# Two-layer attention network with routed experts and a dense expert mixture

A Trainium2 kernel in raw Bass, and a series of changes to it. Each change is traced through the code, then its result is given.

The kernel runs through setup and phases A to D, each phase a hardware loop on every engine that takes part: A brings in input windows, B does attention and routing and scatters token rows to `slot_x`, C runs 64 experts two to a round, and D gathers `slot_y`, does causal attention and mixes 16 experts. PE multiplies into eight PSUM banks, ACT and DVE evacuate and transform, Pool computes reciprocal roots and issues indirect DMAs, and SP issues the plain loads. SBUF buffers are fixed, and `arena` is reused between phases C and D. All order across engines, and within DVE and Pool where a result is used again, comes from `Signal` semaphores: `hold` and `hold_apart` wait for `i * growth + base`, a running total over rounds and phases.

## The inputs

The reference program's inputs, by name, type and shape:

~~~text
x: float32 [16, 256, 64]
L0_tok_W: float32 [128, 320]
L0_tok_b: float32 [128]
L0_tok_gamma: float32 [128]
L0_tok_beta: float32 [128]
L0_attn_Wq: float32 [128, 128]
L0_attn_Wk: float32 [128, 128]
L0_attn_Wv: float32 [128, 128]
L0_attn_Wo: float32 [128, 128]
L0_attn_lq1: float32 [8]
L0_attn_lk1: float32 [8]
L0_attn_lq2: float32 [8]
L0_attn_lk2: float32 [8]
L0_attn_subln_w: float32 [16]
L0_attn_n1_w: float32 [128]
L0_attn_n1_b: float32 [128]
L0_attn_n2_w: float32 [128]
L0_attn_n2_b: float32 [128]
L0_attn_mln1_w: float32 [128]
L0_attn_mln1_b: float32 [128]
L0_attn_mW1: float32 [512, 128]
L0_attn_mb1: float32 [512]
L0_attn_mln2_w: float32 [512]
L0_attn_mln2_b: float32 [512]
L0_attn_mW2: float32 [128, 512]
L0_attn_mb2: float32 [128]
L0_ffn_ln1_g: float32 [128]
L0_ffn_ln1_b: float32 [128]
L0_ffn_wq: float32 [128, 128]
L0_ffn_wk: float32 [128, 128]
L0_ffn_wv: float32 [128, 128]
L0_ffn_wo: float32 [128, 128]
L0_ffn_ln2_g: float32 [128]
L0_ffn_ln2_b: float32 [128]
L0_ffn_wr: float32 [128, 64]
L0_ffn_w1: float32 [64, 128, 512]
L0_ffn_b1: float32 [64, 512]
L0_ffn_w2: float32 [64, 512, 128]
L0_ffn_b2: float32 [64, 128]
L1_attn_Wl: float32 [16, 128, 128]
L1_attn_bl: float32 [16, 128]
L1_attn_Wq: float32 [16, 128, 32]
L1_attn_Wk: float32 [16, 128, 32]
L1_attn_Wv: float32 [16, 128, 32]
L1_attn_Wo: float32 [128, 512]
L1_attn_bo: float32 [128]
L1_ffn_gate_w: float32 [128, 16]
L1_ffn_gate_b: float32 [16]
L1_ffn_w1: float32 [16, 128, 256]
L1_ffn_b1: float32 [16, 256]
L1_ffn_w2: float32 [16, 256, 128]
L1_ffn_b2: float32 [16, 128]
L1_ffn_gamma: float32 [16, 128]
L1_ffn_beta: float32 [16, 128]
~~~

## The kernel

This version passes the check below. Parts that the changes do not touch are left out, as marked.

~~~python
import numpy as np
import concourse.bass as bass
from concourse import mybir
from contextlib import ExitStack
F32 = mybir.dt.float32
BF16 = mybir.dt.bfloat16
U32 = mybir.dt.uint32
I32 = mybir.dt.int32
ALU = mybir.AluOpType
ACT = mybir.ActivationFunctionType
AX = mybir.AxisListType
P = 128
BATCH, FRAMES, CH = 16, 256, 64
CONTEXT = 5
SEQ = FRAMES - (CONTEXT - 1)
WIN = CONTEXT * CH
D = 128
TOK = SEQ // 2
TILES = 4
PAIR = TILES * TOK
ROUNDS = BATCH // 2
N_TOKENS = BATCH * SEQ
EPS = 1e-5
H0, HD0 = 16, 8
V0, VD0 = 8, 16
LAMBDA_INIT = 0.8 - 0.6 * float(np.exp(-0.3 * 0))
MLP = 512
H1, HD1 = 8, 16
E0, F0 = 64, 512
TOP = 2
CAP = 2 * (N_TOKENS * TOP // E0)
H2, HD2 = 16, 32
E1, F1 = 16, 256
EXPERTS_A_ROUND = 2
C_ROUNDS = E0 // EXPERTS_A_ROUND
DROPPED = 1 << 15
MASKED = -1e30
NC_F = MLP // P
ZERO_ROWS = 16
assert CAP == SEQ and LAMBDA_INIT > 0
PHASE_ROUNDS = {"S": 1, "A": ROUNDS, "B": ROUNDS, "C": C_ROUNDS, "D": ROUNDS}
class Signal:
    def __init__(self, sem, growth):
        self.sem, self.growth, self.start = sem, growth, {}
        total = 0
        for phase, rounds in PHASE_ROUNDS.items():
            self.start[phase] = total
            total += rounds * growth.get(phase, 0)
    def value(self, phase, i, n):
        base = self.start[phase] + n
        return i * self.growth.get(phase, 0) + base
def build(nc, T, out):
    with ExitStack() as ctx:
        build_in(nc, T, out, ctx)
def build_in(nc, T, out, ctx):
    def sb(name, shape, dt=F32):
        return ctx.enter_context(nc.sbuf_tensor(name, shape, dt))
    def part(of, at, shape):
        size = int(np.prod(shape[1:]))
        ap = of[0:shape[0], at:at + size]
        if len(shape) == 2:
            return ap
        names = "abc"[:len(shape) - 1]
        return ap.rearrange(f"p ({' '.join(names)}) -> p {' '.join(names)}", **dict(zip(names, shape[1:])))
    def parts(of, at, *shapes):
        found = []
        for shape in shapes:
            found.append(part(of, at, shape))
            at += int(np.prod(shape[1:]))
        assert at <= of.shape[1], at
        return found
    def signal(name, **growth):
        return Signal(ctx.enter_context(nc.semaphore(name)), growth)
    slot_x = nc.dram_tensor("slot_x", [E0 * CAP, D], F32, kind="Internal").ap()
    slot_y = nc.dram_tensor("slot_y", [E0 * CAP, D], F32, kind="Internal").ap()
    psS = [ctx.enter_context(nc.psum_tensor(f"psS{j}", [P, 512], F32)) for j in range(4)]
    psT = [ctx.enter_context(nc.psum_tensor(f"psT{j}", [P, 512], F32)) for j in range(2)]
    psO = ctx.enter_context(nc.psum_tensor("psO", [P, 512], F32))
    psG = ctx.enter_context(nc.psum_tensor("psG", [P, 512], F32))
    psPV = [psO, psG]
    LATE = 7232
    arena = sb("arena", [P, LATE + 2 * E1 * D])
    y_all = sb("y_all", [P, E1 * F1])
    ident = sb("ident", [P, P])
    before = sb("before", [P, P])
    ones = sb("ones", [P, P])
    frac = sb("frac", [P, P])
    causal = sb("causal", [TOK, TOK])
    causal_h = sb("causal_h", [TOK, TOK], BF16)
    ident_h = sb("ident_h", [P, P], BF16)
    eps_t = sb("eps_t", [P, 32])
    mhalf = sb("mhalf", [P, 32])
    iota_i = sb("iota_i", [P, E0], I32)
    iota_f = sb("iota_f", [P, E0])
    colv = {n: sb("c_" + n, [P, 1]) for n in
            ("L0_tok_b", "L0_tok_gamma", "L0_tok_beta", "L0_attn_n1_w", "L0_attn_n1_b", "L0_attn_mln1_w",
# ... lines 97 to 149 left out
    gates_all = sb("gates_all", [TOK, ROUNDS * TILES * TOP])
    slots_all = sb("slots_all", [TOK, ROUNDS * TILES * TOP], U32)
    hT = sb("hT", [P, PAIR])
    h = sb("h", [TOK, TILES, D])
    u = sb("u", [TOK, TILES, D])
    n_ = sb("n_", [TOK, TILES, D])
    m_ = sb("m_", [TOK, TILES, D])
    h1 = sb("h1", [TOK, TILES, D])
    xT = sb("xT", [P, PAIR])
    qT = sb("qT", [P, 4, PAIR])
    kT = sb("kT", [P, 4, PAIR])
    big, sq = qT, kT
    v17 = sb("v17", [TOK, TILES, 8, 17])
    head_rows = sb("head_rows", [P, 4])
    k_head = [sb(f"k_head{j}", [P, SEQ]) for j in range(4)]
    nmax = sb("nmax", [TOK, 4, 2])
    prob = [sb(f"prob{j}", [TOK, 2, SEQ]) for j in range(2)]
    probT = [sb(f"probT{j}", [TOK, 2 * SEQ]) for j in range(2)]
    rden = sb("rden", [TOK, 2, 8])
    o_all = sb("o_all", [TOK, TILES, H2 * HD2])
    xw = o_all[:, :, 0:WIN]
# ... lines 171 to 196 left out
    slot_f = sb("slot_f", [TOK, TILES * TOP])
    drop_f = sb("drop_f", [TOK, TILES * TOP])
    slot_s = sb("slot_s", [TOK, TILES * TOP])
    slot_l = sb("slot_l", [TOK, TILES * TOP])
    slot_u = sb("slot_u", [TOK, TILES * TOP], U32)
    x2 = sb("x2", [TOK, TILES, D])
    in_flight = [parts(arena, s * LATE // 2, [P, F0], [P, NC_F, D], [1, D], [TOK, 2, D], [P, CAP], [P, NC_F, CAP], [TOK, 2, D])
                 for s in range(2)]
    we1, we2, be2, xe, xeT, he, ye = zip(*in_flight)
    v33, gy, hm0, hm1, nrm0, nrm1, nrg, acc = parts(
        arena, 0, [TOK, TILES, H2, HD2 + 1], [TOK, TILES * TOP, D], [P, 2, PAIR], [P, 2, PAIR], [TOK, TILES, D],
        [TOK, TILES, D], [TOK, TILES, D], [TOK, TILES, D])
    hm, nrm = (hm0, hm1), (nrm0, nrm1)
    slot_c = sb("slot_c", [TOK, TILES * TOP], U32)
    gate_c = sb("gate_c", [TOK, TILES * TOP])
    hot1 = sb("hot1", [TOK, TILES, TOP, E1])
    comb2 = sb("comb2", [TOK, TILES, TOP, E1])
    comb = sb("comb", [TOK, TILES, E1])
    combT = sb("combT", [E1, PAIR])
    s16 = sb("s16", [TOK, TILES, E1])
    e_st = [sb(f"e_st{s}", [TOK, TILES, 6]) for s in range(2)]
    e_mv = [sb(f"e_mv{s}", [TOK, TILES, 2]) for s in range(2)]
    e_e = sb("e_e", [TOK, TILES])
    e_r = sb("e_r", [TOK, TILES])
    e_s = [sb(f"e_s{s}", [TOK, TILES]) for s in range(2)]
    LN_B, LN_D = 7, 2
    FM_B, FM_D = 6, 2
    HEADS_B, HEADS_D = 2 * (H0 + H1), 2 * H2
# ... lines 225 to 255 left out
    q_ready = signal("q_ready", B=4 + 2, D=4)
    k_psum = signal("k_psum", B=4 + 2, D=4)
    k_ready = signal("k_ready", B=4 + 2, D=4)
    v_psum = signal("v_psum", B=2, D=4)
    v_ready = signal("v_ready", B=2, D=4)
    scored = signal("scored", B=HEADS_B, D=HEADS_D)
    k_masked = signal("k_masked", B=HEADS_B, D=HEADS_D)
    maxed = signal("maxed", B=HEADS_B, D=HEADS_D)
    probs = signal("probs", B=HEADS_B, D=HEADS_D)
    turned = signal("turned", B=HEADS_B, D=HEADS_D)
    taken = [signal(f"taken{j}", B=HEADS_B // 2, D=HEADS_D // 2) for j in range(2)]
    mixed = signal("mixed", B=HEADS_B, D=HEADS_D)
    recip = signal("recip", B=HEADS_B // 4, D=HEADS_D // 4)
    normed = signal("normed", B=HEADS_B // 4, D=HEADS_D // 4)
    chain = signal("chain", B=29, D=14)
    diff_ms = signal("diff_ms", B=1)
    diff_e = signal("diff_e", B=1)
# ... lines 273 to 290 left out
    N = EXPERTS_A_ROUND
# ... lines 292 to 315 left out
    me_r = signal("me_r", D=E1)
    me_scale = signal("me_scale", D=E1)
    me_norm = signal("me_norm", D=E1)
    me_g = signal("me_g", D=E1)
    me_acc = signal("me_acc", D=E1)
    stored = signal("stored", D=16)
    due = {}
    def hold(eng, sig, phase, i, n):
        eng.wait_ge(sig.sem, sig.value(phase, i, n))
    def hold_apart(eng, sig, phase, i, n):
        name = str(eng.engine)
        if name not in due:
            due[name] = eng.alloc_register(f"due_{len(due)}")
        eng.reg_mov(due[name], sig.value(phase, i, n))
        eng.wait_ge(ready.sem, 1)
        eng.wait_ge(sig.sem, due[name])
    def bc(ap, axis, shape):
        return ap.unsqueeze(axis).broadcast_to(shape)
    tile = lambda t: slice(t * TOK, (t + 1) * TOK)
    def column(name):
        return T[name].rearrange("(p o) -> p o", o=1)
    loads = [(nat_tok[:, :], T["L0_tok_W"])]
# ... lines 338 to 362 left out
    ]
    def heads(ap, n, hd):
        return ap.rearrange("p (n d) -> p n d", d=hd)
    turns = [(nat_tok[:, 0:128], w_tok[:, 0, :], None), (nat_tok[:, 128:256], w_tok[:, 1, :], None),
# ... lines 367 to 378 left out
    RING = 4
    N_TURNS = len(turns)
# ... lines 381 to 383 left out
    def take_turned(eng, copy, phase, i, off, m, causal_):
        hold(eng, turned, phase, i, off + m + 1)
        if m >= 2:
            hold(eng, mixed, phase, i, off + m - 1)
        if causal_:
            copy(eng, probT[m % 2][:, 0:SEQ], psT[m % 2][0:TOK, 0:SEQ])
            copy(eng, probT[m % 2][:, SEQ + TOK:2 * SEQ], psT[m % 2][0:TOK, SEQ + TOK:2 * SEQ]).then_inc(taken[m % 2].sem, 1)
        else:
            copy(eng, probT[m % 2][:, :], psT[m % 2][0:TOK, 0:2 * SEQ]).then_inc(taken[m % 2].sem, 1)
    def gates(dve, v, phase, i, link):
        hold(dve, top_exp, phase, i, 1)
        link(phase, i, v.tensor_scalar(den[:, :], ex[:, :], 1.0, None, ALU.add))
        link(phase, i, v.reciprocal(gate[:, :, 0], den[:, :]))
        link(phase, i, v.tensor_tensor(gate[:, :, 1], ex[:, :], gate[:, :, 0], ALU.mult))
    CONSTS = 3 + 3 + 6 + 1 + 4 + 1
    CLEARS = E0 * CAP // (126 * ZERO_ROWS)
    block = ctx.enter_context(nc.Block())
    @block.sync
    def _(sp):
        for dst, src in loads:
            sp.dma_start(dst, src, allow_slow_non_contiguous=True).then_inc(loaded.sem, 16)
        sp.wait_ge(const_made.sem, CONSTS)
        rows = slot_x.rearrange("(n p r) d -> n p (r d)", p=126, r=ZERO_ROWS)
        for n in range(rows.shape[0]):
            sp.dma_start(rows[n], zero_t[:, :]).then_inc(cleared.sem, 16)
        with sp.Fori(0, ROUNDS) as i:
            hold_apart(sp, win_psum, "A", i, 0)
            for b in range(2):
                for half in range(2):
                    src = bass.AP(T["x"].tensor, (i * 2 + b) * (FRAMES * CH) + half * TOK * CH,
                                  [[CH, TOK], [1, WIN]])
                    sp.dma_start(xw[:, 2 * b + half, :], src).then_inc(win_in.sem, 16)
        sp.wait_ge(scattered.sem, scattered.value("C", 0, 0))
        sp.wait_ge(round_done.sem, round_done.value("C", 0, 0))
        for dst, src in expert_loads:
            sp.dma_start(dst, src, allow_slow_non_contiguous=True).then_inc(loaded_e.sem, 16)
        with sp.Fori(0, C_ROUNDS) as i:
            for s in range(2):
                e = i * 2 + s
                hold_apart(sp, ed_psum[s], "C", i, 0)
                sp.dma_start(xe[s][:, :, :], bass.AP(slot_x.tensor, e * (CAP * D), [[D, TOK], [TOK * D, 2], [1, D]])).then_inc(ew_in[s].sem, 16)
                sp.dma_start(we1[s][:, :], bass.AP(T["L0_ffn_w1"].tensor, e * (D * F0), [[F0, P], [1, F0]])).then_inc(ew_in[s].sem, 16)
                sp.dma_start(we2[s][:, :, :], bass.AP(T["L0_ffn_w2"].tensor, e * (D * F0), [[D, P], [P * D, NC_F], [1, D]])).then_inc(ew_in[s].sem, 16)
                sp.dma_start(be2[s][:, :], bass.AP(T["L0_ffn_b2"].tensor, e * D, [[D, 1], [1, D]])).then_inc(ew_in[s].sem, 16)
        with sp.Fori(0, ROUNDS) as i:
            hold_apart(sp, me_acc, "D", i, E1)
# ... lines 430 to 433 left out
    def _(pool):
# ... lines 435 to 452 left out
        for w in (wq0, wk0, wq1, wk1):
            g.memset(w[:, :, :], 0.0).then_inc(const_made.sem, 1)
        g.memset(v17[:, :, :, VD0:VD0 + 1], 1.0).then_inc(const_made.sem, 1)
        pool.wait_ge(bn_link.sem, 1)
        g.tensor_tensor(bn_e[:, :], bn_mv[:, 1:2], eps_t[:, 0:1], ALU.add).then_inc(bn_pool.sem, 1)
        pool.wait_ge(bn_pool.sem, 1)
        g.tensor_tensor(bn_r[:, :], bn_e[:, :], mhalf[:, 0:1], ALU.pow).then_inc(bn_pool.sem, 1)
        def rstd(phase, i, k, n, src, e_sig, mid, r_sig, dst, given):
            hold_apart(pool, given, phase, i, k + 1)
            g.tensor_tensor(mid, src, eps_t[0:TOK, 0:n], ALU.add).then_inc(e_sig.sem, 1)
            hold_apart(pool, e_sig, phase, i, k + 1)
            g.tensor_tensor(dst, mid, mhalf[0:TOK, 0:n], ALU.pow).then_inc(r_sig.sem, 1)
        def norm(phase, i, k):
            rstd(phase, i, k, TILES, ln_mv[:, :, 1], ln_eps, ln_e[:, :], ln_rstd, ln_r[:, :], ln_aggr)
        with pool.Fori(0, ROUNDS) as i:
            norm("B", i, 0)
            norm("B", i, 1)
            rstd("B", i, 0, TILES * V0, ms1[:, :], diff_e, ms2[:, :], diff_r, ms[:, :], diff_ms)
            norm("B", i, 2)
            norm("B", i, 3)
            rstd("B", i, 0, TILES, mm2[:, :], down_e, ln_e[:, :], down_r, ln_r[:, :], down_var)
            for k in range(4, LN_B):
                norm("B", i, k)
            pool.wait_ge(cleared.sem, 16 * CLEARS)
            hold_apart(pool, slots_ready, "B", i, 1)
            for t in range(TILES):
                for k in range(TOP):
                    c = t * TOP + k
                    g.indirect_dma_start(out=slot_x, out_offset=bass.IndirectOffsetOnAxis(ap=slot_u[:, c:c + 1], axis=0),
                                         in_=x2[:, t, :], in_offset=None, bounds_check=E0 * CAP - 1,
                                         oob_is_err=False).then_inc(scattered.sem, 16)
        with pool.Fori(0, C_ROUNDS) as i:
            for s in range(2):
                hold_apart(pool, ye_ready, "C", i, s + 1)
                g.dma_start(bass.AP(slot_y.tensor, (i * 2 + s) * (CAP * D), [[D, TOK], [TOK * D, 2], [1, D]]),
                            ye[s][:, :, :]).then_inc(ye_out[s].sem, 16)
        for s in range(2):
            pool.wait_ge(ye_out[s].sem, 16 * C_ROUNDS)
        with pool.Fori(0, ROUNDS) as i:
            hold_apart(pool, idx_ready, "D", i, 1)
            for c in range(TILES * TOP):
                g.indirect_dma_start(out=gy[:, c, :], out_offset=None, in_=slot_y,
                                     in_offset=bass.IndirectOffsetOnAxis(ap=slot_c[:, c:c + 1], axis=0),
                                     bounds_check=E0 * CAP - 1, oob_is_err=False).then_inc(gathered.sem, 16)
            norm("D", i, 0)
            norm("D", i, 1)
            def scale(e):
                s = e % 2
                rstd("D", i, e, TILES, e_mv[s][:, :, 1], me_e, e_e[:, :], me_r, e_r[:, :], me_var)
                hold_apart(pool, me_r, "D", i, e + 1)
                g.tensor_tensor(e_s[s][:, :], e_r[:, :], comb[:, :, e], ALU.mult).then_inc(me_scale.sem, 1)
            scale(0)
            for e in range(E1):
# ... lines 506 to 508 left out
                g.tensor_tensor(nrg[:, :, :], nrm[e % 2][:, :, :], bc(gamma_b[:, e, :], 1, [TOK, TILES, D]),
                                ALU.mult).then_inc(me_g.sem, 1)
                hold_apart(pool, me_g, "D", i, e + 1)
                g.tensor_tensor(acc[:, :, :], acc[:, :, :], nrg[:, :, :], ALU.add).then_inc(me_acc.sem, 1)
                hold_apart(pool, me_acc, "D", i, e + 1)
    @block.scalar
    def _(act):
# ... lines 516 to 523 left out
        def feature_major(phase, i, k, weight, bias):
            hold(act, fm_psum, phase, i, k + 1)
            more = {}
            if weight is not None:
                more["scale"] = weight[:, :]
            if bias is not None:
                more["bias"] = bias[:, :]
            a.activation(xT[:, :], psG[:, 0:PAIR], ACT.Identity, **more).then_inc(fm_ready.sem, 1)
        def queries(phase, i, k, groups, scale, bias):
            for g in range(groups):
                hold(act, q_psum, phase, i, k + g + 1)
                more = {"bias": bias[:, g:g + 1]} if bias is not None else {}
                a.activation(qT[:, g, :], psS[g][:, 0:PAIR], ACT.Identity, scale=scale, **more).then_inc(q_ready.sem, 1)
        def attention(phase, i, off, steps, causal_):
            for m in range(steps + 1):
                if m < steps:
                    hold(act, maxed, phase, i, off + m + 1)
                    if m >= 2:
                        hold(act, turned, phase, i, off + m - 1)
                    for t in range(2):
                        keys = TOK if causal_ and t == 0 else SEQ
                        last = a.activation(prob[m % 2][:, t, 0:keys], psS[m % 4][0:TOK, t * 256:t * 256 + keys],
                                            ACT.Exp, bias=nmax[:, m % 4, t:t + 1])
                    last.then_inc(probs.sem, 1)
                if m >= 1 and (m - 1) % 2 == 1:
                    take(act, phase, i, off, m - 1, causal_)
        def take_copy(eng, dst, src):
            return nc.scalar.copy(dst, src) if eng is act else nc.vector.tensor_copy(dst, src)
        def take(eng, phase, i, off, m, causal_):
            take_turned(eng, take_copy, phase, i, off, m, causal_)
# ... lines 554 to 585 left out
        with act.Fori(0, ROUNDS) as i:
# ... lines 587 to 589 left out
            for c in range(4):
                hold(act, cat_psum, "D", i, c + 1)
                a.copy(big[:, c, :], psS[c][:, 0:PAIR]).then_inc(cat_T.sem, 1)
            feature_major("D", i, 1, None, None)
            hold(act, top_diff, "D", i, 1)
# ... lines 595 to 604 left out
    def _(dve):
        v = nc.vector
        count = [0]
        def step(ins):
            count[0] += 1
            ins.then_inc(dve_link.sem, 1)
            dve.wait_ge(dve_link.sem, count[0])
        dve.wait_ge(const_made.sem, CONSTS)
        dve.wait_ge(loaded.sem, 16 * len(loads))
        v.tensor_copy(iota_f[:, :], iota_i[:, :])
        v.tensor_reduce(head_rows[:, :], ident[:, :].rearrange("p (j r) -> p j r", j=4), AX.X, ALU.add)
        v.tensor_copy(ident_h[:, :], ident[:, :])
        v.tensor_copy(causal_h[:, :], causal[:, :])
        v.memset(w2m[:, :, D:D + 1], 1.0 / MLP)
        v.tensor_scalar(colv["sub_w8"][:, :], colv["sub_w"][:, :], 1.0 - LAMBDA_INIT, None, ALU.mult)
        for w, src in ((wq1, nat_fq), (wk1, nat_fk)):
            v.tensor_copy(w[:, :, :].rearrange("p g (j s) -> p (g j) s", s=32)[:, :, 0:HD1], heads(src[:, :], H1, HD1))
        for j, (x, y) in enumerate((("lq1", "lk1"), ("lq2", "lk2"))):
            step(v.tensor_tensor(lam_t[:, j, :], rowb["L0_attn_" + x][:, :], rowb["L0_attn_" + y][:, :], ALU.mult))
        v.tensor_reduce(lam_s[:, :], lam_t[:, :, :], AX.X, ALU.add)
        for k, (src, dst, hd) in enumerate(turns):
            dve.wait_ge(prep_psum.sem, k + 1)
            rows, cols = src.shape[1], src.shape[0]
            ps = psS[k % RING][0:rows, 0:cols]
            v.tensor_copy(dst, ps if hd is None else heads(ps, cols // hd, hd)).then_inc(prep_done.sem, 1)
        dve.wait_ge(prep_done.sem, N_TURNS)
        for c in range(NC_F):
# ... lines 632 to 634 left out
        dve.wait_ge(prep_pool.sem, 1)
        v.tensor_tensor(w2m[:, :, 0:D], w2w[:, :, :], bc(psS[0][:, 0:D], 1, [P, NC_F, D]), ALU.subtract).then_inc(prep_done.sem, 1)
        dve.wait_ge(prep_psum.sem, STEP_B2)
        v.tensor_tensor(b2m_row[:, :], psS[1][0:1, 0:D], mb2_row[:, :], ALU.add).then_inc(prep_done.sem, 1)
# ... lines 639 to 645 left out
        for k, dst in ((STEP_QB, qb2), (STEP_KB, kb2)):
            dve.wait_ge(prep_psum.sem, k + 0)
            v.tensor_copy(dst[:, :], psT[0 if dst is qb2 else 1][:, 0:4]).then_inc(prep_done.sem, 1)
        dve.wait_ge(prep_psum.sem, STEP_VB)
        v.tensor_copy(vb_row[:, :], psO[0:1, :]).then_inc(prep_done.sem, 1)
# ... lines 651 to 666 left out
        dve.wait_ge(bn_pool.sem, 2)
        v.tensor_tensor(bn_s[:, :], bn_r[:, :], colv["L0_tok_gamma"][:, :], ALU.mult).then_inc(bn_link.sem, 1)
        dve.wait_ge(bn_link.sem, 2)
        v.tensor_tensor(bn_m[:, :], bn_mv[:, 0:1], bn_s[:, :], ALU.mult).then_inc(bn_link.sem, 1)
        dve.wait_ge(bn_link.sem, 3)
        v.tensor_tensor(bn_c[:, :], colv["L0_tok_beta"][:, :], bn_m[:, :], ALU.subtract).then_inc(bn_ready.sem, 1)
        done = [0]
        def link(phase, i, ins):
            done[0] += 1
            ins.then_inc(chain.sem, 1)
            hold_apart(dve, chain, phase, i, done[0])
        def chain_ends(phase):
            assert done[0] == chain.growth[phase], (phase, done[0])
            done[0] = 0
        def norm(phase, i, k, src, dst):
            for t in range(TILES):
                last = v.bn_stats(ln_st[:, t, :], src[t])
            last.then_inc(ln_stats.sem, 1)
            hold_apart(dve, ln_stats, phase, i, k + 1)
            for t in range(TILES):
                last = v.bn_aggr(ln_mv[:, t, :], ln_st[:, t, :])
            last.then_inc(ln_aggr.sem, 1)
            hold(dve, ln_rstd, phase, i, k + 1)
            for t in range(TILES):
                last = v.tensor_scalar(dst[:, t, :], src[t], ln_mv[:, t, 0:1], ln_r[:, t:t + 1], ALU.subtract, ALU.mult)
            last.then_inc(ln_out.sem, 1)
            hold(dve, ln_out, phase, i, k + 1)
        def tiles(x):
            return [x[:, t, :] for t in range(TILES)]
        def keys(phase, i, k, groups, bias):
            for g in range(groups):
                hold(dve, k_psum, phase, i, k + g + 1)
                src = psS[g][:, 0:PAIR]
                ins = v.tensor_copy(kT[:, g, :], src) if bias is None else v.tensor_scalar(kT[:, g, :], src, bias[:, g:g + 1], None, ALU.add)
                ins.then_inc(k_ready.sem, 1)
        def attention(phase, i, off, H, vd, o, causal_, k_ready_n):
            steps = 2 * H
            group0 = off // 4
            def mask(m):
                b, n = m // H, m % H
                if m >= 4:
                    hold(dve, scored, phase, i, off + m - 3)
                v.tensor_scalar(k_head[m % 4][:, :], kT[:, n // 4, b * SEQ:(b + 1) * SEQ], head_rows[:, n % 4:n % 4 + 1], None,
                                ALU.mult).then_inc(k_masked.sem, 1)
            def maximum(m):
                hold(dve, scored, phase, i, off + m + 1)
                s = psS[m % 4]
                if causal_:
                    v.tensor_reduce(nmax[:, m % 4, 0:1], s[0:TOK, 0:TOK], AX.X, ALU.max, negate=True)
                    v.tensor_reduce(nmax[:, m % 4, 1:2], s[0:TOK, 256:256 + SEQ], AX.X, ALU.max, negate=True).then_inc(maxed.sem, 1)
                else:
                    v.tensor_reduce(nmax[:, m % 4, :], s[0:TOK, :].rearrange("p (t k) -> p t k", t=2)[:, :, 0:SEQ],
                                    AX.X, ALU.max, negate=True).then_inc(maxed.sem, 1)
            def divide(m):
                gr = m // 4
                hold(dve, mixed, phase, i, off + m + 1)
                ps = psPV[gr % 2][0:TOK, 0:8 * (vd + 1)].rearrange("p (n t d) -> p n t d", n=4, t=2)
                rd = rden[:, gr % 2, :].rearrange("p (n t) -> p n t", n=4)
                v.reciprocal(rd, ps[:, :, :, vd]).then_inc(recip.sem, 1)
                hold(dve, recip, phase, i, group0 + gr + 1)
                b, n0 = m // H, m % H - 3
                dst = o[:, 2 * b:2 * b + 2, n0 * vd:(n0 + 4) * vd].rearrange("p t (n d) -> p n t d", n=4)
                v.tensor_tensor(dst, ps[:, :, :, 0:vd], bc(rd, 3, [TOK, 4, 2, vd]), ALU.mult).then_inc(normed.sem, 1)
            hold(dve, k_ready, phase, i, k_ready_n)
            for m in range(4):
                mask(m)
            maximum(0)
            maximum(1)
            for m in range(steps):
                if m + 4 < steps:
                    mask(m + 4)
                if m + 2 < steps:
                    maximum(m + 2)
                if m % 2 == 0:
                    take_turned(dve, lambda eng, dst, src: v.tensor_copy(dst, src), phase, i, off, m, causal_)
                if m >= 1 and (m - 1) % 4 == 3:
                    divide(m - 1)
            divide(steps - 1)
        with dve.Fori(0, ROUNDS) as i:
# ... lines 746 to 748 left out
            norm("B", i, 0, tiles(h), u)
            norm("B", i, 1, tiles(u), n_)
            keys("B", i, 0, 4, None)
            hold(dve, v_psum, "B", i, 1)
            v.tensor_copy(v17[:, :, :, 0:VD0], psG[0:TOK, :].rearrange("p (t n d) -> p t n d", t=TILES, d=VD0)).then_inc(v_ready.sem, 1)
            o0 = o_all[:, :, 0:H0 * VD0]
            attention("B", i, 0, H0, VD0, o_all, False, 4)
            hold(dve, normed, "B", i, 2 * H0 // 4)
            for t in range(TILES):
                pair = o_all[:, t, 0:H0 * VD0].rearrange("p (n two d) -> p n two d", two=2, d=VD0)
                last = v.scalar_tensor_tensor(oc[:, t * V0:(t + 1) * V0, :], pair[:, :, 1, :], neg_lam[:, :], pair[:, :, 0, :], ALU.mult, ALU.add)
            link("B", i, last)
            link("B", i, v.tensor_tensor(ocs[:, :, :], oc[:, :, :], oc[:, :, :], ALU.mult))
            link("B", i, v.tensor_reduce(ms[:, :], ocs[:, :, :], AX.X, ALU.add))
            v.tensor_scalar(ms1[:, :], ms[:, :], 1.0 / VD0, None, ALU.mult).then_inc(diff_ms.sem, 1)
            hold(dve, diff_r, "B", i, 1)
            v.tensor_tensor(n_[:, :, :].rearrange("p t (n d) -> p (t n) d", d=VD0), oc[:, :, :], bc(ms[:, :], 2, [TOK, TILES * V0, VD0]),
                            ALU.mult).then_inc(diff_out.sem, 1)
            hold(dve, proj_psum, "B", i, 1)
            norm("B", i, 2, [psS[0][0:TOK, t * D:(t + 1) * D] for t in range(TILES)], n_)
# ... lines 769 to 775 left out
            for c in range(NC_F):
                hold(dve, up_act, "B", i, c + 1)
                v.tensor_tensor(sq[:, c, :], big[:, c, :], big[:, c, :], ALU.mult).then_inc(up_sq.sem, 1)
            hold(dve, down_psum, "B", i, 1)
            for j in range(2):
# ... lines 781 to 788 left out
            link("B", i, last)
            norm("B", i, 4, tiles(h), u)
            norm("B", i, 5, tiles(u), n_)
            keys("B", i, 4, 2, None)
            hold(dve, v_psum, "B", i, 2)
            v.tensor_copy(v17[:, :, :, 0:HD1], psG[0:TOK, :].rearrange("p (t n d) -> p t n d", t=TILES, d=HD1)).then_inc(v_ready.sem, 1)
            attention("B", i, 2 * H0, H1, HD1, n_, False, 6)
            hold(dve, proj_psum, "B", i, 2)
            link("B", i, v.tensor_tensor(u[:, :, :], u[:, :, :], psS[0][0:TOK, :].rearrange("p (t d) -> p t d", t=TILES), ALU.add))
            norm("B", i, 6, tiles(u), n_)
            link("B", i, v.tensor_tensor(n_[:, :, :], n_[:, :, :], row("L0_ffn_ln2_g"), ALU.mult))
            hold(dve, scattered, "B", i, 0)
            v.tensor_tensor(x2[:, :, :], n_[:, :, :], row("L0_ffn_ln2_b"), ALU.add).then_inc(x2_ready.sem, 1)
            hold_apart(dve, x2_ready, "B", i, 1)
            v.tensor_tensor(hx_all[:, bass.ds(i * (TILES * D), TILES * D)], h[:, :, :].rearrange("p t d -> p (t d)"),
# ... lines 804 to 829 left out
            link("B", i, v.tensor_tensor(slot_s[:, :], slot_f[:, :], drop_f[:, :], ALU.add))
            v.tensor_copy(slot_u[:, :], slot_s[:, :]).then_inc(slots_ready.sem, 1)
            link("B", i, v.tensor_tensor(slot_l[:, :], slot_f[:, :], slot_l[:, :], ALU.min))
            v.tensor_copy(slots_all[:, bass.ds(i * (TILES * TOP), TILES * TOP)], slot_l[:, :])
            v.tensor_tensor(gates_all[:, bass.ds(i * (TILES * TOP), TILES * TOP)], gate[:, :, :].rearrange("p t k -> p (t k)"),
                            keep[:, :], ALU.mult).then_inc(round_done.sem, 1)
            chain_ends("B")
        with dve.Fori(0, C_ROUNDS) as i:
            for s in range(2):
                hold(dve, xe_psum, "C", i, s + 1)
                v.tensor_copy(xeT[s][:, :], psG[:, s * 256:s * 256 + CAP]).then_inc(xe_T.sem, 1)
            for s in range(2):
                hold(dve, ed_psum[s], "C", i, 1)
                hold(dve, ye_out[s], "C", i, 0)
                v.tensor_copy(ye[s][:, :, :], psT[s][0:TOK, 0:2 * D].rearrange("p (t d) -> p t d", t=2)).then_inc(ye_ready.sem, 1)
        v.memset(v33[:, :, :, HD2:HD2 + 1], 1.0)
        with dve.Fori(0, ROUNDS) as i:
# ... lines 847 to 856 left out
            norm("D", i, 0, tiles(h), u)
            keys("D", i, 0, 4, kb2)
            for t in range(TILES):
                hold(dve, v_psum, "D", i, t + 1)
                v.tensor_tensor(v33[:, t, :, 0:HD2], [psT[0], psT[1], psO, psG][t][0:TOK, :].rearrange("p (n d) -> p n d", d=HD2),
                                vb2[:, :].rearrange("p (n d) -> p n d", d=HD2), ALU.add).then_inc(v_ready.sem, 1)
            attention("D", i, 0, H2, HD2, o_all, True, 4)
            hold(dve, proj_psum, "D", i, 1)
            link("D", i, v.tensor_tensor(h[:, :, :], h[:, :, :], psG[0:TOK, :].rearrange("p (t d) -> p t d", t=TILES), ALU.add))
            link("D", i, v.tensor_tensor(h[:, :, :], h[:, :, :], bc(rowb["L1_attn_bo"][:, :], 1, [TOK, TILES, D]), ALU.add))
            norm("D", i, 1, tiles(h), u)
            hold(dve, gate_psum, "D", i, 1)
            link("D", i, v.tensor_tensor(s16[:, :, :], psT[0][0:TOK, 0:TILES * E1].rearrange("p (t e) -> p t e", t=TILES),
# ... lines 870 to 885 left out
            hold(dve, combT_psum, "D", i, 1)
            v.tensor_copy(combT[:, :], psT[1][0:E1, 0:PAIR]).then_inc(combT_ready.sem, 1)
            hold(dve, beta_psum, "D", i, 1)
            hold(dve, stored, "D", i, 0)
            v.tensor_tensor(acc[:, :, :], h[:, :, :], psG[0:TOK, :].rearrange("p (t d) -> p t d", t=TILES), ALU.add).then_inc(acc_ready.sem, 1)
            def stats(e):
                s = e % 2
                if e >= 2:
                    hold(dve, me_scale, "D", i, e - 1)
                hold(dve, md_psum, "D", i, e + 1)
                for t in range(TILES):
                    last = v.bn_stats(e_st[s][:, t, :], psT[s][0:TOK, t * D:(t + 1) * D])
                last.then_inc(me_stats.sem, 1)
                hold_apart(dve, me_stats, "D", i, e + 1)
                for t in range(TILES):
                    last = v.bn_aggr(e_mv[s][:, t, :], e_st[s][:, t, :])
                last.then_inc(me_var.sem, 1)
            stats(0)
            for e in range(E1):
                s = e % 2
                if e + 1 < E1:
                    stats(e + 1)
# ... lines 908 to 918 left out
    def _(pe):
        mmul = nc.tensor.matmul
        pe.wait_ge(const_made.sem, CONSTS)
        pe.wait_ge(loaded.sem, 16 * len(loads))
        for k, (src, dst, hd) in enumerate(turns):
            rows, cols = src.shape[1], src.shape[0]
            if k >= RING:
                pe.wait_ge(prep_done.sem, k - RING + 1)
            nc.tensor.transpose(psS[k % RING][0:rows, 0:cols], src, ident[0:cols, 0:cols]).then_inc(prep_psum.sem, 1)
        pe.wait_ge(prep_done.sem, N_TURNS)
        pe.wait_ge(prep_pool.sem, 1)
# ... lines 930 to 950 left out
        pe.wait_ge(prep_done.sem, STEP_VB)
        mmul(psG[0:TOK, :], ones[0:1, 0:TOK], vb_row[:, :], start=True, stop=True).then_inc(prep_psum.sem, 1)
        pe.wait_ge(ready.sem, 1)
        with pe.Fori(0, ROUNDS) as i:
# ... lines 955 to 967 left out
        def turn_to_features(phase, i, src):
            for t in range(TILES):
                last = nc.tensor.transpose(psG[:, tile(t)], src[:, t, :], ident[0:TOK, 0:TOK])
            last.then_inc(fm_psum.sem, 1)
        def project(phase, i, k, groups, wq, wk, v_tiles):
            for g in range(groups):
                mmul(psS[g][:, 0:PAIR], wq[g], xT[:, :], start=True, stop=True).then_inc(q_psum.sem, 1)
            v_tiles()
            for g in range(groups):
                hold(pe, q_ready, phase, i, k + g + 1)
                mmul(psS[g][:, 0:PAIR], wk[g], xT[:, :], start=True, stop=True).then_inc(k_psum.sem, 1)
        def attention(phase, i, off, H, hd, vd, v_of, causal_, heads_a_value):
            steps = 2 * H
            def scores(m):
                b, n = m // H, m % H
                j, g = n % 4, n // 4
                hold(pe, k_masked, phase, i, off + m + 1)
                if m >= 4:
                    hold(pe, probs, phase, i, off + m - 3)
                for t in range(2):
                    keys = TOK if causal_ and t == 0 else SEQ
                    at = t * 256
                    last = mmul(psS[j][0:TOK, at:at + keys], qT[:, g, tile(2 * b + t)], k_head[m % 4][:, 0:keys],
                                start=True, stop=not causal_)
                    if causal_:
                        last = mmul(psS[j][0:TOK, at + t * TOK:at + (t + 1) * TOK], ident_h[0:TOK, 0:TOK], causal_h[:, :], start=False, stop=True)
                last.then_inc(scored.sem, 1)
            def turn(m):
                hold(pe, probs, phase, i, off + m + 1)
                if m >= 2:
                    hold(pe, taken[m % 2], phase, i, (off + m) // 2)
                for c in range(2):
                    for t in range(2):
                        if causal_ and t < c:
                            continue
                        last = nc.tensor.transpose(psT[m % 2][0:TOK, c * SEQ + t * TOK:c * SEQ + (t + 1) * TOK],
                                                   prob[m % 2][:, t, c * TOK:(c + 1) * TOK], ident[0:TOK, 0:TOK])
                last.then_inc(turned.sem, 1)
            def mix(m):
                b, n = m // H, m % H
                hold(pe, taken[m % 2], phase, i, (off + m) // 2 + 1)
                if m % 4 == 0 and m >= 8:
                    hold(pe, normed, phase, i, (off + m) // 4 - 1)
                for t in range(2):
                    last_c = 0 if causal_ and t == 0 else 1
                    at = ((n % 4) * 2 + t) * (vd + 1)
                    for c in range(last_c + 1):
                        last = mmul(psPV[(m // 4) % 2][0:TOK, at:at + vd + 1], probT[m % 2][:, c * SEQ + t * TOK:c * SEQ + (t + 1) * TOK],
                                    v_of(2 * b + c, n // heads_a_value), start=c == 0, stop=c == last_c)
                last.then_inc(mixed.sem, 1)
            for m in range(3):
                scores(m)
            for m in range(steps):
                if m + 3 < steps:
                    scores(m + 3)
                turn(m)
                if m:
                    mix(m - 1)
            mix(steps - 1)
        def v_small(phase, i, k, w):
            for t in range(TILES):
                last = mmul(psG[0:TOK, t * D:(t + 1) * D], xT[:, tile(t)], w[:, :], start=True, stop=True)
            last.then_inc(v_psum.sem, 1)
        def out_projection(w):
            for t in range(TILES):
                last = mmul(psS[0][0:TOK, t * D:(t + 1) * D], xT[:, tile(t)], w[:, :], start=True, stop=True)
            last.then_inc(proj_psum.sem, 1)
# ... lines 1035 to 1093 left out
            def rows_to_features(s):
                hold(pe, ew_in[s], "C", i, 16 * 4)
                hold(pe, xe_T, "C", i, s)
                for t in range(2):
                    last = nc.tensor.transpose(psG[:, s * 256 + t * TOK:s * 256 + (t + 1) * TOK], xe[s][:, t, :], ident[0:TOK, 0:TOK])
                last.then_inc(xe_psum.sem, 1)
            def up(s):
                hold(pe, xe_T, "C", i, s + 1)
                hold(pe, eu_act, "C", i, 2 * s)
                for c in range(NC_F):
                    last = mmul(psS[2 * s + c // 2][:, (c % 2) * 256:(c % 2) * 256 + CAP], we1[s][:, c * P:(c + 1) * P], xeT[s][:, :],
                                start=True, stop=True)
                    if c % 2:
                        last.then_inc(eu_psum.sem, 1)
            def down(s):
                hold(pe, eu_act, "C", i, 2 * s + 2)
                hold(pe, ye_ready, "C", i, s)
                for t in range(2):
                    for c in range(NC_F):
                        mmul(psT[s][0:TOK, t * D:(t + 1) * D], he[s][:, c, tile(t)], we2[s][:, c, :], start=c == 0, stop=False)
                    last = mmul(psT[s][0:TOK, t * D:(t + 1) * D], ones[0:1, 0:TOK], be2[s][:, :], start=False, stop=True)
                last.then_inc(ed_psum[s].sem, 1)
# ... lines 1116 to 1127 left out
            def v_wide():
                for t, ps in enumerate((psT[0], psT[1], psO, psG)):
                    mmul(ps[0:TOK, :], xT[:, tile(t)], wv2[:, :], start=True, stop=True).then_inc(v_psum.sem, 1)
# ... lines 1131 to 1158 left out
            def up(e):
                s = e % 2
                for c in range(2):
                    if e >= 2:
                        hold(pe, mu_act, "D", i, 2 * (e - 2) + c + 1)
                    mmul(psS[2 * s + c][:, 0:PAIR], w1e[:, e, c * P:(c + 1) * P], xT[:, :], start=True, stop=True).then_inc(mu_psum.sem, 1)
            def down(e):
                s = e % 2
                hold(pe, mu_act, "D", i, 2 * e + 2)
                if e >= 2:
                    hold(pe, me_norm, "D", i, e - 1)
                for t in range(TILES):
                    for c in range(2):
                        mmul(psT[s][0:TOK, t * D:(t + 1) * D], hm[s][:, c, tile(t)], w2e[:, e, c, :], start=c == 0, stop=False)
                    last = mmul(psT[s][0:TOK, t * D:(t + 1) * D], ones[0:1, 0:TOK], b2_row1[:, e, :], start=False, stop=True)
                last.then_inc(md_psum.sem, 1)
# ... lines 1175 to 1179 left out
_OUT = (BATCH, SEQ, D)
def kernel(**inputs):
# ... lines 1182 to 1187 left out
    for name, value in inputs.items():
        a = _np.ascontiguousarray(value)
        arrays["in_" + name] = a
        handles[name] = nc.dram_tensor("in_" + name, a.shape, _mybir.dt.from_np(a.dtype), kind="ExternalInput").ap()
    result = nc.dram_tensor("result", _OUT, _mybir.dt.float32, kind="ExternalOutput").ap()
# ... lines 1193 to 1196 left out
~~~

## The check

Each version is built for the chip and then run in the instruction-level simulator with its race detector on. The run must end, and the outputs must be finite and agree with the reference within bounds. A version can fail by a data race (a PSUM bank conflict among them), a semaphore race, a deadlock, NaN or inf, wrong values, a read of memory that it has not written, or a refusal by the build. The simulator fills memory that was never written with NaN and refuses most reads of bytes that still belong to an earlier tile.

## Change 1, to the kernel above

This one passes the check and is taken as given; some later changes start from it.

~~~diff
--- before.py
+++ after.py
@@ -3,7 +3,6 @@
 from concourse import mybir
 from contextlib import ExitStack
 F32 = mybir.dt.float32
-BF16 = mybir.dt.bfloat16
 U32 = mybir.dt.uint32
 I32 = mybir.dt.int32
 ALU = mybir.AluOpType
@@ -86,8 +85,6 @@
     ones = sb("ones", [P, P])
     frac = sb("frac", [P, P])
     causal = sb("causal", [TOK, TOK])
-    causal_h = sb("causal_h", [TOK, TOK], BF16)
-    ident_h = sb("ident_h", [P, P], BF16)
     eps_t = sb("eps_t", [P, 32])
     mhalf = sb("mhalf", [P, 32])
     iota_i = sb("iota_i", [P, E0], I32)
@@ -160,8 +157,6 @@
     kT = sb("kT", [P, 4, PAIR])
     big, sq = qT, kT
     v17 = sb("v17", [TOK, TILES, 8, 17])
-    head_rows = sb("head_rows", [P, 4])
-    k_head = [sb(f"k_head{j}", [P, SEQ]) for j in range(4)]
     nmax = sb("nmax", [TOK, 4, 2])
     prob = [sb(f"prob{j}", [TOK, 2, SEQ]) for j in range(2)]
     probT = [sb(f"probT{j}", [TOK, 2 * SEQ]) for j in range(2)]
@@ -259,7 +254,6 @@
     v_psum = signal("v_psum", B=2, D=4)
     v_ready = signal("v_ready", B=2, D=4)
     scored = signal("scored", B=HEADS_B, D=HEADS_D)
-    k_masked = signal("k_masked", B=HEADS_B, D=HEADS_D)
     maxed = signal("maxed", B=HEADS_B, D=HEADS_D)
     probs = signal("probs", B=HEADS_B, D=HEADS_D)
     turned = signal("turned", B=HEADS_B, D=HEADS_D)
@@ -473,8 +467,8 @@
             rstd("B", i, 0, TILES, mm2[:, :], down_e, ln_e[:, :], down_r, ln_r[:, :], down_var)
             for k in range(4, LN_B):
                 norm("B", i, k)
+            hold_apart(pool, slots_ready, "B", i, 1)
             pool.wait_ge(cleared.sem, 16 * CLEARS)
-            hold_apart(pool, slots_ready, "B", i, 1)
             for t in range(TILES):
                 for k in range(TOP):
                     c = t * TOP + k
@@ -612,9 +606,6 @@
         dve.wait_ge(const_made.sem, CONSTS)
         dve.wait_ge(loaded.sem, 16 * len(loads))
         v.tensor_copy(iota_f[:, :], iota_i[:, :])
-        v.tensor_reduce(head_rows[:, :], ident[:, :].rearrange("p (j r) -> p j r", j=4), AX.X, ALU.add)
-        v.tensor_copy(ident_h[:, :], ident[:, :])
-        v.tensor_copy(causal_h[:, :], causal[:, :])
         v.memset(w2m[:, :, D:D + 1], 1.0 / MLP)
         v.tensor_scalar(colv["sub_w8"][:, :], colv["sub_w"][:, :], 1.0 - LAMBDA_INIT, None, ALU.mult)
         for w, src in ((wq1, nat_fq), (wk1, nat_fk)):
@@ -699,15 +690,9 @@
                 src = psS[g][:, 0:PAIR]
                 ins = v.tensor_copy(kT[:, g, :], src) if bias is None else v.tensor_scalar(kT[:, g, :], src, bias[:, g:g + 1], None, ALU.add)
                 ins.then_inc(k_ready.sem, 1)
-        def attention(phase, i, off, H, vd, o, causal_, k_ready_n):
+        def attention(phase, i, off, H, vd, o, causal_):
             steps = 2 * H
             group0 = off // 4
-            def mask(m):
-                b, n = m // H, m % H
-                if m >= 4:
-                    hold(dve, scored, phase, i, off + m - 3)
-                v.tensor_scalar(k_head[m % 4][:, :], kT[:, n // 4, b * SEQ:(b + 1) * SEQ], head_rows[:, n % 4:n % 4 + 1], None,
-                                ALU.mult).then_inc(k_masked.sem, 1)
             def maximum(m):
                 hold(dve, scored, phase, i, off + m + 1)
                 s = psS[m % 4]
@@ -727,14 +712,9 @@
                 b, n0 = m // H, m % H - 3
                 dst = o[:, 2 * b:2 * b + 2, n0 * vd:(n0 + 4) * vd].rearrange("p t (n d) -> p n t d", n=4)
                 v.tensor_tensor(dst, ps[:, :, :, 0:vd], bc(rd, 3, [TOK, 4, 2, vd]), ALU.mult).then_inc(normed.sem, 1)
-            hold(dve, k_ready, phase, i, k_ready_n)
-            for m in range(4):
-                mask(m)
             maximum(0)
             maximum(1)
             for m in range(steps):
-                if m + 4 < steps:
-                    mask(m + 4)
                 if m + 2 < steps:
                     maximum(m + 2)
                 if m % 2 == 0:
@@ -752,7 +732,7 @@
             hold(dve, v_psum, "B", i, 1)
             v.tensor_copy(v17[:, :, :, 0:VD0], psG[0:TOK, :].rearrange("p (t n d) -> p t n d", t=TILES, d=VD0)).then_inc(v_ready.sem, 1)
             o0 = o_all[:, :, 0:H0 * VD0]
-            attention("B", i, 0, H0, VD0, o_all, False, 4)
+            attention("B", i, 0, H0, VD0, o_all, False)
             hold(dve, normed, "B", i, 2 * H0 // 4)
             for t in range(TILES):
                 pair = o_all[:, t, 0:H0 * VD0].rearrange("p (n two d) -> p n two d", two=2, d=VD0)
@@ -792,7 +772,7 @@
             keys("B", i, 4, 2, None)
             hold(dve, v_psum, "B", i, 2)
             v.tensor_copy(v17[:, :, :, 0:HD1], psG[0:TOK, :].rearrange("p (t n d) -> p t n d", t=TILES, d=HD1)).then_inc(v_ready.sem, 1)
-            attention("B", i, 2 * H0, H1, HD1, n_, False, 6)
+            attention("B", i, 2 * H0, H1, HD1, n_, False)
             hold(dve, proj_psum, "B", i, 2)
             link("B", i, v.tensor_tensor(u[:, :, :], u[:, :, :], psS[0][0:TOK, :].rearrange("p (t d) -> p t d", t=TILES), ALU.add))
             norm("B", i, 6, tiles(u), n_)
@@ -860,7 +840,7 @@
                 hold(dve, v_psum, "D", i, t + 1)
                 v.tensor_tensor(v33[:, t, :, 0:HD2], [psT[0], psT[1], psO, psG][t][0:TOK, :].rearrange("p (n d) -> p n d", d=HD2),
                                 vb2[:, :].rearrange("p (n d) -> p n d", d=HD2), ALU.add).then_inc(v_ready.sem, 1)
-            attention("D", i, 0, H2, HD2, o_all, True, 4)
+            attention("D", i, 0, H2, HD2, o_all, True)
             hold(dve, proj_psum, "D", i, 1)
             link("D", i, v.tensor_tensor(h[:, :, :], h[:, :, :], psG[0:TOK, :].rearrange("p (t d) -> p t d", t=TILES), ALU.add))
             link("D", i, v.tensor_tensor(h[:, :, :], h[:, :, :], bc(rowb["L1_attn_bo"][:, :], 1, [TOK, TILES, D]), ALU.add))
@@ -981,16 +961,16 @@
             def scores(m):
                 b, n = m // H, m % H
                 j, g = n % 4, n // 4
-                hold(pe, k_masked, phase, i, off + m + 1)
+                rows = slice(32 * j, 32 * j + hd)
                 if m >= 4:
                     hold(pe, probs, phase, i, off + m - 3)
                 for t in range(2):
                     keys = TOK if causal_ and t == 0 else SEQ
                     at = t * 256
-                    last = mmul(psS[j][0:TOK, at:at + keys], qT[:, g, tile(2 * b + t)], k_head[m % 4][:, 0:keys],
+                    last = mmul(psS[j][0:TOK, at:at + keys], qT[rows, g, tile(2 * b + t)], kT[rows, g, b * SEQ:b * SEQ + keys],
                                 start=True, stop=not causal_)
                     if causal_:
-                        last = mmul(psS[j][0:TOK, at + t * TOK:at + (t + 1) * TOK], ident_h[0:TOK, 0:TOK], causal_h[:, :], start=False, stop=True)
+                        last = mmul(psS[j][0:TOK, at + t * TOK:at + (t + 1) * TOK], ident[0:TOK, 0:TOK], causal[:, :], start=False, stop=True)
                 last.then_inc(scored.sem, 1)
             def turn(m):
                 hold(pe, probs, phase, i, off + m + 1)
~~~

## Change 2, on top of change 1

~~~diff
--- before.py
+++ after.py
@@ -209,7 +209,7 @@
     comb = sb("comb", [TOK, TILES, E1])
     combT = sb("combT", [E1, PAIR])
     s16 = sb("s16", [TOK, TILES, E1])
-    e_st = [sb(f"e_st{s}", [TOK, TILES, 6]) for s in range(2)]
+    e_st = sb("e_st", [TOK, TILES, 6])
     e_mv = [sb(f"e_mv{s}", [TOK, TILES, 2]) for s in range(2)]
     e_e = sb("e_e", [TOK, TILES])
     e_r = sb("e_r", [TOK, TILES])
@@ -467,8 +467,8 @@
             rstd("B", i, 0, TILES, mm2[:, :], down_e, ln_e[:, :], down_r, ln_r[:, :], down_var)
             for k in range(4, LN_B):
                 norm("B", i, k)
+            pool.wait_ge(cleared.sem, 16 * CLEARS)
             hold_apart(pool, slots_ready, "B", i, 1)
-            pool.wait_ge(cleared.sem, 16 * CLEARS)
             for t in range(TILES):
                 for k in range(TOP):
                     c = t * TOP + k
@@ -874,11 +874,11 @@
                     hold(dve, me_scale, "D", i, e - 1)
                 hold(dve, md_psum, "D", i, e + 1)
                 for t in range(TILES):
-                    last = v.bn_stats(e_st[s][:, t, :], psT[s][0:TOK, t * D:(t + 1) * D])
+                    last = v.bn_stats(e_st[:, t, :], psT[s][0:TOK, t * D:(t + 1) * D])
                 last.then_inc(me_stats.sem, 1)
                 hold_apart(dve, me_stats, "D", i, e + 1)
                 for t in range(TILES):
-                    last = v.bn_aggr(e_mv[s][:, t, :], e_st[s][:, t, :])
+                    last = v.bn_aggr(e_mv[s][:, t, :], e_st[:, t, :])
                 last.then_inc(me_var.sem, 1)
             stats(0)
             for e in range(E1):
~~~

The change replaces the two `e_st` buffers with one that all experts share, and puts the Pool engine's `cleared` wait ahead of its `slots_ready` wait. Two things are to be checked: whether `bn_stats` of one expert writes `e_st` only after `bn_aggr` of the expert before has read it, and whether the scatter into `slot_x` still follows both the zeroing and `slot_u`.

`stats(0)` is followed directly by the loop's first pass, which calls `stats(1)`. In `stats(0)` four `v.bn_stats` write `e_st[:, t, :]`, the last raises `me_stats`, `hold_apart(dve, me_stats, "D", i, e + 1)` waits for it, and four `v.bn_aggr` read `e_st[:, t, :]`, the last raising `me_var`. `stats(1)` skips `if e >= 2`, so the one wait ahead of its `bn_stats` is `hold(dve, md_psum, "D", i, e + 1)`, which counts PE's `down(1)` and not `me_var`. DVE has waited for its own work only through expert 0's `bn_stats`. The Trainium skill's VectorE page calls the DRAIN between operations a start-to-start gap, not a visibility fence, so sharing a queue alone does not order these two accesses. Expert 1's write of `e_st` is unordered against expert 0's read.

`CLEARS` is 64 * 252 // (126 * 16) = 8, and SP issues eight zeroing DMAs of 16 each, meeting `16 * CLEARS`. The `slot_u` copy raises `slots_ready`. Both Pool waits still precede every scatter, so this place holds. The shared `e_st` is a data race between experts 0 and 1.

Verdict: it fails with a data race.

Result: the version failed with a data race.

~~~text
RaceCondition: Single-core race (core 0)
WRITE(e_st) without proper synchronization with prior op READ(e_st) which is DVE instruction #2417, but this WRITE is only synchronized with DVE instructions through #2416.
Prior Instruction I-3408 : DVE BNStatsAggregate wait:S[me_stats]>=R[DVE_due_3] out=[dt.float32@e_mv0_set:[[8, 126], [1, 2]]] in=[dt.float32@e_st_set:[[24, 126], [1, 6]]] 
Current Instruction I-3415 : DVE BNStats wait:S[md_psum]>=R[DVE_tmp_3412] out=[dt.float32@e_st_set:[[24, 126], [1, 6]]] in=[dt.float32@psT1_set:[[512, 126], [1, 128]]] 
~~~

## Change 3, to the kernel above

~~~diff
--- before.py
+++ after.py
@@ -200,9 +200,13 @@
     slot_l = sb("slot_l", [TOK, TILES * TOP])
     slot_u = sb("slot_u", [TOK, TILES * TOP], U32)
     x2 = sb("x2", [TOK, TILES, D])
-    in_flight = [parts(arena, s * LATE // 2, [P, F0], [P, NC_F, D], [1, D], [TOK, 2, D], [P, CAP], [P, NC_F, CAP], [TOK, 2, D])
-                 for s in range(2)]
-    we1, we2, be2, xe, xeT, he, ye = zip(*in_flight)
+    SETS = EXPERTS_A_ROUND
+    SET = 2 * F0 + D + 2 * D
+    loads_in_flight = [parts(arena, s * SET, [P, F0], [P, NC_F, D], [1, D], [TOK, 2, D]) for s in range(SETS)]
+    we1, we2, be2, xe = zip(*loads_in_flight)
+    xeT0, xeT1, ye0, ye1 = parts(arena, SETS * SET, [P, CAP], [P, CAP], [TOK, 2, D], [TOK, 2, D])
+    xeT, ye = (xeT0, xeT1), (ye0, ye1)
+    he = [x[:, :, 0:CAP] for x in (qT, kT)]
     v33, gy, hm0, hm1, nrm0, nrm1, nrg, acc = parts(
         arena, 0, [TOK, TILES, H2, HD2 + 1], [TOK, TILES * TOP, D], [P, 2, PAIR], [P, 2, PAIR], [TOK, TILES, D],
         [TOK, TILES, D], [TOK, TILES, D], [TOK, TILES, D])
~~~

The change lays out the expert buffers in `arena` anew and moves `he` out of it into slices of `qT` and `kT`. Two things are to be checked: whether every write and read of `he` is ordered against the uses of `qT` and `kT` in phases B and D, and whether `v33`, `gy` and `hm0` are written only after the expert buffers now beneath them are finished with.

`he[s]` is columns 0 to 251 of four planes of `qT` or `kT`, and `down(s)` reads `he[s][:, c, tile(t)]` with c to 3 and t to 1, inside it. Its filling lies between `eu_psum`, raised by `up(s)`, and `eu_act`, awaited by `down(s)`. The Trainium skill's TensorE page has matmuls complete in program order, so `eu_psum` follows PE's phase-B reads and the previous round's `down(s)`. DVE's phase-B uses end before `round_done`, which SP awaits before the expert loads, and `rows_to_features` holds `ew_in[s]` for those loads ahead of `up(s)`. ACT's own phase-B writes of `qT` are counted by `q_ready` and `up_act`, which PE and DVE await. In phase D, DVE writes `kT` after its `ed_psum[s]` waits, and `queries` writes `qT` after `q_psum`, counted by later matmuls.

`SET` is 1408: loads fill columns 0 to 2815, `xeT` 2816 to 3319, `ye` 3320 to 3831. The memset of `v33` (0 to 2111) follows both last `ed_psum` waits. `gy` (2112 to 3135) follows Pool's waits for 16 * 32 on each `ye_out[s]`, behind `ye_ready` and `ed_psum`. `hm0` (3136 to 4143) serves phase-D experts, whose input descends from `norm("D", i, 0, tiles(h), u)`; that holds `ln_rstd`, raised by Pool after those `ye_out` waits.

Verdict: it passes the check.

Result: the version passed the check.

## Change 4, on top of change 1

~~~diff
--- before.py
+++ after.py
@@ -209,7 +209,7 @@
     comb = sb("comb", [TOK, TILES, E1])
     combT = sb("combT", [E1, PAIR])
     s16 = sb("s16", [TOK, TILES, E1])
-    e_st = [sb(f"e_st{s}", [TOK, TILES, 6]) for s in range(2)]
+    e_st = sb("e_st", [TOK, TILES, 6])
     e_mv = [sb(f"e_mv{s}", [TOK, TILES, 2]) for s in range(2)]
     e_e = sb("e_e", [TOK, TILES])
     e_r = sb("e_r", [TOK, TILES])
@@ -313,16 +313,12 @@
     me_g = signal("me_g", D=E1)
     me_acc = signal("me_acc", D=E1)
     stored = signal("stored", D=16)
-    due = {}
     def hold(eng, sig, phase, i, n):
         eng.wait_ge(sig.sem, sig.value(phase, i, n))
     def hold_apart(eng, sig, phase, i, n):
-        name = str(eng.engine)
-        if name not in due:
-            due[name] = eng.alloc_register(f"due_{len(due)}")
-        eng.reg_mov(due[name], sig.value(phase, i, n))
+        value = eng.snap(sig.value(phase, i, n))
         eng.wait_ge(ready.sem, 1)
-        eng.wait_ge(sig.sem, due[name])
+        eng.wait_ge(sig.sem, value)
     def bc(ap, axis, shape):
         return ap.unsqueeze(axis).broadcast_to(shape)
     tile = lambda t: slice(t * TOK, (t + 1) * TOK)
@@ -467,8 +463,8 @@
             rstd("B", i, 0, TILES, mm2[:, :], down_e, ln_e[:, :], down_r, ln_r[:, :], down_var)
             for k in range(4, LN_B):
                 norm("B", i, k)
+            pool.wait_ge(cleared.sem, 16 * CLEARS)
             hold_apart(pool, slots_ready, "B", i, 1)
-            pool.wait_ge(cleared.sem, 16 * CLEARS)
             for t in range(TILES):
                 for k in range(TOP):
                     c = t * TOP + k
@@ -870,15 +866,15 @@
             v.tensor_tensor(acc[:, :, :], h[:, :, :], psG[0:TOK, :].rearrange("p (t d) -> p t d", t=TILES), ALU.add).then_inc(acc_ready.sem, 1)
             def stats(e):
                 s = e % 2
+                hold(dve, md_psum, "D", i, e + 1)
+                for t in range(TILES):
+                    last = v.bn_stats(e_st[:, t, :], psT[s][0:TOK, t * D:(t + 1) * D])
+                last.then_inc(me_stats.sem, 1)
                 if e >= 2:
                     hold(dve, me_scale, "D", i, e - 1)
-                hold(dve, md_psum, "D", i, e + 1)
-                for t in range(TILES):
-                    last = v.bn_stats(e_st[s][:, t, :], psT[s][0:TOK, t * D:(t + 1) * D])
-                last.then_inc(me_stats.sem, 1)
                 hold_apart(dve, me_stats, "D", i, e + 1)
                 for t in range(TILES):
-                    last = v.bn_aggr(e_mv[s][:, t, :], e_st[s][:, t, :])
+                    last = v.bn_aggr(e_mv[s][:, t, :], e_st[:, t, :])
                 last.then_inc(me_var.sem, 1)
             stats(0)
             for e in range(E1):
~~~

The change shares one `e_st` among experts, moves the `me_scale` wait after `bn_stats`, replaces the `due` registers in `hold_apart` with `snap`, and swaps two Pool waits. Two things are to be checked: whether `bn_stats` writes `e_st` only after the preceding expert's `bn_aggr` has read it, and whether `bn_aggr` overwrites `e_mv[s]` only after the Pool engine has read its earlier contents.

In `stats(e)` the order is now `md_psum` wait, four `v.bn_stats` into `e_st[:, t, :]`, the `me_scale` wait for `e >= 2`, the `me_stats` wait, and four `v.bn_aggr` reading `e_st[:, t, :]`, the last of which raises `me_var`. `stats(0)` is followed directly by `stats(1)` in the loop's first pass. Ahead of expert 1's `bn_stats` stands only `hold(dve, md_psum, "D", i, e + 1)`, which counts PE's `down(1)` into `psT[1]`; it says nothing of `me_var`. DVE's last wait on its own work was for `me_stats` at expert 0, so it covers that expert's `bn_stats` and none of its `bn_aggr`. By the Trainium skill's VectorE page the DRAIN is a start-to-start gap and no visibility fence. The write of the shared `e_st` is unordered against the read.

From expert 2 on, `bn_aggr` of expert e overwrites `e_mv[s]`, last filled for expert e - 2. Pool reads that in `rstd` before raising `me_scale` to e - 1, and `hold(dve, me_scale, "D", i, e - 1)` still precedes `bn_aggr`. This place holds. The race on `e_st` remains, between experts 0 and 1.

Verdict: it fails with a data race.

Result: the version failed with a data race.

~~~text
RaceCondition: Single-core race (core 0)
WRITE(e_st) without proper synchronization with prior op READ(e_st) which is DVE instruction #2417, but this WRITE is only synchronized with DVE instructions through #2416.
Prior Instruction I-3220 : DVE BNStatsAggregate wait:S[me_stats]>=R[DVE_tmp_3211] out=[dt.float32@e_mv0_set:[[8, 126], [1, 2]]] in=[dt.float32@e_st_set:[[24, 126], [1, 6]]] 
Current Instruction I-3227 : DVE BNStats wait:S[md_psum]>=R[DVE_tmp_3224] out=[dt.float32@e_st_set:[[24, 126], [1, 6]]] in=[dt.float32@psT1_set:[[512, 126], [1, 128]]] 
~~~

## Change 5, on top of change 1

~~~diff
--- before.py
+++ after.py
@@ -209,7 +209,7 @@
     comb = sb("comb", [TOK, TILES, E1])
     combT = sb("combT", [E1, PAIR])
     s16 = sb("s16", [TOK, TILES, E1])
-    e_st = [sb(f"e_st{s}", [TOK, TILES, 6]) for s in range(2)]
+    e_st = sb("e_st", [TOK, TILES, 6])
     e_mv = [sb(f"e_mv{s}", [TOK, TILES, 2]) for s in range(2)]
     e_e = sb("e_e", [TOK, TILES])
     e_r = sb("e_r", [TOK, TILES])
@@ -257,7 +257,7 @@
     maxed = signal("maxed", B=HEADS_B, D=HEADS_D)
     probs = signal("probs", B=HEADS_B, D=HEADS_D)
     turned = signal("turned", B=HEADS_B, D=HEADS_D)
-    taken = [signal(f"taken{j}", B=HEADS_B // 2, D=HEADS_D // 2) for j in range(2)]
+    taken = signal("taken", B=HEADS_B, D=HEADS_D)
     mixed = signal("mixed", B=HEADS_B, D=HEADS_D)
     recip = signal("recip", B=HEADS_B // 4, D=HEADS_D // 4)
     normed = signal("normed", B=HEADS_B // 4, D=HEADS_D // 4)
@@ -313,16 +313,12 @@
     me_g = signal("me_g", D=E1)
     me_acc = signal("me_acc", D=E1)
     stored = signal("stored", D=16)
-    due = {}
     def hold(eng, sig, phase, i, n):
         eng.wait_ge(sig.sem, sig.value(phase, i, n))
     def hold_apart(eng, sig, phase, i, n):
-        name = str(eng.engine)
-        if name not in due:
-            due[name] = eng.alloc_register(f"due_{len(due)}")
-        eng.reg_mov(due[name], sig.value(phase, i, n))
+        value = eng.snap(sig.value(phase, i, n))
         eng.wait_ge(ready.sem, 1)
-        eng.wait_ge(sig.sem, due[name])
+        eng.wait_ge(sig.sem, value)
     def bc(ap, axis, shape):
         return ap.unsqueeze(axis).broadcast_to(shape)
     tile = lambda t: slice(t * TOK, (t + 1) * TOK)
@@ -381,9 +377,9 @@
             hold(eng, mixed, phase, i, off + m - 1)
         if causal_:
             copy(eng, probT[m % 2][:, 0:SEQ], psT[m % 2][0:TOK, 0:SEQ])
-            copy(eng, probT[m % 2][:, SEQ + TOK:2 * SEQ], psT[m % 2][0:TOK, SEQ + TOK:2 * SEQ]).then_inc(taken[m % 2].sem, 1)
+            copy(eng, probT[m % 2][:, SEQ + TOK:2 * SEQ], psT[m % 2][0:TOK, SEQ + TOK:2 * SEQ]).then_inc(taken.sem, 1)
         else:
-            copy(eng, probT[m % 2][:, :], psT[m % 2][0:TOK, 0:2 * SEQ]).then_inc(taken[m % 2].sem, 1)
+            copy(eng, probT[m % 2][:, :], psT[m % 2][0:TOK, 0:2 * SEQ]).then_inc(taken.sem, 1)
     def gates(dve, v, phase, i, link):
         hold(dve, top_exp, phase, i, 1)
         link(phase, i, v.tensor_scalar(den[:, :], ex[:, :], 1.0, None, ALU.add))
@@ -467,8 +463,8 @@
             rstd("B", i, 0, TILES, mm2[:, :], down_e, ln_e[:, :], down_r, ln_r[:, :], down_var)
             for k in range(4, LN_B):
                 norm("B", i, k)
+            pool.wait_ge(cleared.sem, 16 * CLEARS)
             hold_apart(pool, slots_ready, "B", i, 1)
-            pool.wait_ge(cleared.sem, 16 * CLEARS)
             for t in range(TILES):
                 for k in range(TOP):
                     c = t * TOP + k
@@ -870,15 +866,15 @@
             v.tensor_tensor(acc[:, :, :], h[:, :, :], psG[0:TOK, :].rearrange("p (t d) -> p t d", t=TILES), ALU.add).then_inc(acc_ready.sem, 1)
             def stats(e):
                 s = e % 2
+                hold(dve, md_psum, "D", i, e + 1)
+                for t in range(TILES):
+                    last = v.bn_stats(e_st[:, t, :], psT[s][0:TOK, t * D:(t + 1) * D])
+                last.then_inc(me_stats.sem, 1)
                 if e >= 2:
                     hold(dve, me_scale, "D", i, e - 1)
-                hold(dve, md_psum, "D", i, e + 1)
-                for t in range(TILES):
-                    last = v.bn_stats(e_st[s][:, t, :], psT[s][0:TOK, t * D:(t + 1) * D])
-                last.then_inc(me_stats.sem, 1)
                 hold_apart(dve, me_stats, "D", i, e + 1)
                 for t in range(TILES):
-                    last = v.bn_aggr(e_mv[s][:, t, :], e_st[s][:, t, :])
+                    last = v.bn_aggr(e_mv[s][:, t, :], e_st[:, t, :])
                 last.then_inc(me_var.sem, 1)
             stats(0)
             for e in range(E1):
@@ -975,7 +971,7 @@
             def turn(m):
                 hold(pe, probs, phase, i, off + m + 1)
                 if m >= 2:
-                    hold(pe, taken[m % 2], phase, i, (off + m) // 2)
+                    hold(pe, taken, phase, i, off + m - 1)
                 for c in range(2):
                     for t in range(2):
                         if causal_ and t < c:
@@ -985,7 +981,7 @@
                 last.then_inc(turned.sem, 1)
             def mix(m):
                 b, n = m // H, m % H
-                hold(pe, taken[m % 2], phase, i, (off + m) // 2 + 1)
+                hold(pe, taken, phase, i, off + m + 1)
                 if m % 4 == 0 and m >= 8:
                     hold(pe, normed, phase, i, (off + m) // 4 - 1)
                 for t in range(2):
~~~

The change merges the two `taken` semaphores, shares one `e_st`, moves the `me_scale` wait after `bn_stats`, uses `snap` in `hold_apart`, and swaps two Pool waits. Two things are to be checked: whether `bn_stats` writes `e_st` only after the preceding `bn_aggr` has read it, and whether a `taken` count of `off + m + 1` means that the copy for step `m` itself has finished.

`stats(1)` directly follows `stats(0)`, and ahead of its `bn_stats` stands only the `md_psum` wait; `bn_aggr` of expert 0 raises `me_var`, which is not awaited there. Expert 1's write of the single `e_st` is therefore unordered against expert 0's read. This is a fault, but it lies in phase D, which DVE enters after its loops for B and C.

In phase B, DVE copies even steps (`if m % 2 == 0:`) and ACT copies odd ones (`if m >= 1 and (m - 1) % 2 == 1:`), and both raise the one `taken`. PE runs `turn(0)`, `turn(1)`, then `mix(0)`, which waits for `taken` at 1 in round 0. ACT's copy of step 1 needs `turned` at 2, given by `turn(1)`, and `maxed` at 3, which DVE raises in `maximum(2)`, ahead of its own step-0 copy. `take_turned` holds `mixed` only for `m >= 2`. Either copy may thus make the first increment, and a count of `off + m + 1` does not identify step `m`. If ACT comes first, `mix(0)` may read `probT[0]` before DVE has filled it. This semaphore race in B is met first.

Verdict: it fails with a semaphore race.

Result: the version failed with a semaphore race.

~~~text
SemaphoreRace: Activation (I-830) increments semaphore 140:taken from 1 to 2 and is not ordered after PE (I-3827)'s wait for it >= 1, which can be met by DVE (I-2067) (incremented it to 1) and also by this update: on hardware the wait may pass after either.
~~~
